# A change to a kernel

A Trainium2 kernel in Tile for eight cores. Each change is traced through the code before it is run; then its result is given, and at the end why.

## The reference

~~~python
import numpy as np
import jax
import jax.numpy as jnp
def _softmax(x, axis=-1):
    return jax.nn.softmax(x, axis=axis)
def _gelu(x):
    return jax.nn.gelu(x, approximate=True)
def _silu(x):
    return jax.nn.silu(x)
def _sigmoid(x):
    return jax.nn.sigmoid(x)
def _layernorm(x, axis=-1, eps=1e-05):
    m = jnp.mean(x, axis=axis, keepdims=True)
    v = jnp.var(x, axis=axis, keepdims=True)
    return (x - m) / jnp.sqrt(v + eps)
def _scatter_add(tgt, idx, src, axis=0):
    return tgt.at[idx].add(src)
def _segment_sum(src, seg, n):
    return jax.ops.segment_sum(src, seg, n)
kernel_name = 'mk_seq_postln_d1_jaxref_r8_f42381'
def setup_float32(seed: int=0):
    np.random.seed(seed)
    _w = jnp.asarray
    def _L0_attn_setup():
        import jax, jax.numpy as jnp
        import numpy as np
        HIDDEN = 512
        NUM_HEADS = 32
        HEAD_DIM = HIDDEN // NUM_HEADS
        def _fp8_roundtrip(x):
            return x.astype(jnp.float8_e4m3fn).astype(jnp.float32)
        key = jax.random.key(0)
        ks = jax.random.split(key, 10)
        B, S = (2, 512)
        hidden_states = jax.random.normal(ks[0], (B, S, HIDDEN), dtype=jnp.float32)
        scale = 0.02
        def lin(kw, kb):
            w = jax.random.normal(kw, (HIDDEN, HIDDEN), dtype=jnp.float32) * scale
            b = jax.random.normal(kb, (HIDDEN,), dtype=jnp.float32) * scale
            return (w, b)
        wq, bq = lin(ks[1], ks[2])
        wk, bk = lin(ks[3], ks[4])
        wv, bv = lin(ks[5], ks[6])
        wl, bl = lin(ks[7], ks[8])
        wq, bq = (_fp8_roundtrip(wq), _fp8_roundtrip(bq))
        wk, bk = (_fp8_roundtrip(wk), _fp8_roundtrip(bk))
        wv, bv = (_fp8_roundtrip(wv), _fp8_roundtrip(bv))
        return {'hidden_states': hidden_states, 'wq': wq, 'bq': bq, 'wk': wk, 'bk': bk, 'wv': wv, 'bv': bv, 'wl': wl, 'bl': bl}
    _L0_attn_in = _L0_attn_setup()
    def _L0_ffn_setup():
        import jax, jax.numpy as jnp
        import numpy as np
        NF4_CODE = jnp.array([-1.0, -0.6961928009986877, -0.5250730514526367, -0.39491748809814453, -0.28444138169288635, -0.18477343022823334, -0.09105003625154495, 0.0, 0.07958029955625534, 0.16093020141124725, 0.24611230194568634, 0.33791524171829224, 0.44070982933044434, 0.5626170039176941, 0.7229568362236023, 1.0], dtype=jnp.float32)
        BLOCKSIZE = 64
        def nf4_quant_dequant(w):
            shape = w.shape
            flat = w.reshape(-1, BLOCKSIZE)
            absmax = jnp.max(jnp.abs(flat), axis=1, keepdims=True)
            normalized = flat / jnp.where(absmax == 0, 1.0, absmax)
            bounds = (NF4_CODE[:-1] + NF4_CODE[1:]) * 0.5
            idx = jnp.searchsorted(bounds, normalized)
            return (NF4_CODE[idx] * absmax).reshape(shape)
        key = jax.random.key(0)
        k1, k2, k3, kx = jax.random.split(key, 4)
        D, H = (512, 1376)
        scale = 0.02
        w1 = jax.random.normal(k1, (H, D), jnp.float32) * scale
        w2 = jax.random.normal(k2, (H, D), jnp.float32) * scale
        w3 = jax.random.normal(k3, (D, H), jnp.float32) * scale
        x = jax.random.normal(kx, (2, 256, D), jnp.float32)
        return {'x': x, 'w1': w1, 'w2': w2, 'w3': w3}
    _L0_ffn_in = _L0_ffn_setup()
    _d = {'L0_attn_hidden_states': _L0_attn_in['hidden_states'], 'L0_attn_wq': _L0_attn_in['wq'], 'L0_attn_bq': _L0_attn_in['bq'], 'L0_attn_wk': _L0_attn_in['wk'], 'L0_attn_bk': _L0_attn_in['bk'], 'L0_attn_wv': _L0_attn_in['wv'], 'L0_attn_bv': _L0_attn_in['bv'], 'L0_attn_wl': _L0_attn_in['wl'], 'L0_attn_bl': _L0_attn_in['bl'], 'L0_ffn_w1': _L0_ffn_in['w1'], 'L0_ffn_w2': _L0_ffn_in['w2'], 'L0_ffn_w3': _L0_ffn_in['w3']}
    _x0 = _d['L0_attn_hidden_states']
    _d['L0_attn_hidden_states'] = jax.random.normal(jax.random.fold_in(jax.random.key(0), 1), (4, 512, 512), dtype=_x0.dtype)
    del _x0
    return _d
def reference_float32(L0_attn_hidden_states, L0_attn_wq, L0_attn_bq, L0_attn_wk, L0_attn_bk, L0_attn_wv, L0_attn_bv, L0_attn_wl, L0_attn_bl, L0_ffn_w1, L0_ffn_w2, L0_ffn_w3):
    def _L0_attn_ref(hidden_states, wq, bq, wk, bk, wv, bv, wl, bl):
        import jax, jax.numpy as jnp
        import numpy as np
        HIDDEN = 512
        NUM_HEADS = 32
        HEAD_DIM = HIDDEN // NUM_HEADS
        def _fp8_roundtrip(x):
            return x.astype(jnp.float8_e4m3fn).astype(jnp.float32)
        B, S, E = hidden_states.shape
        H, D = (NUM_HEADS, HEAD_DIM)
        q = (hidden_states @ wq.T + bq).reshape(B, S, H, D)
        k = (hidden_states @ wk.T + bk).reshape(B, S, H, D)
        v = (hidden_states @ wv.T + bv).reshape(B, S, H, D)
        latent = hidden_states @ wl.T + bl
        scores = jnp.einsum('bshd,bstd->bsht', q, k) / np.sqrt(D).astype(np.float32)
        probs = jax.nn.softmax(scores, axis=-1)
        context = jnp.einsum('bsht,bstd->bshd', probs, v).reshape(B, S, E)
        return context
    def _L0_ffn_ref(x, w1, w2, w3):
        import jax, jax.numpy as jnp
        import numpy as np
        NF4_CODE = jnp.array([-1.0, -0.6961928009986877, -0.5250730514526367, -0.39491748809814453, -0.28444138169288635, -0.18477343022823334, -0.09105003625154495, 0.0, 0.07958029955625534, 0.16093020141124725, 0.24611230194568634, 0.33791524171829224, 0.44070982933044434, 0.5626170039176941, 0.7229568362236023, 1.0], dtype=jnp.float32)
        BLOCKSIZE = 64
        def nf4_quant_dequant(w):
            shape = w.shape
            flat = w.reshape(-1, BLOCKSIZE)
            absmax = jnp.max(jnp.abs(flat), axis=1, keepdims=True)
            normalized = flat / jnp.where(absmax == 0, 1.0, absmax)
            bounds = (NF4_CODE[:-1] + NF4_CODE[1:]) * 0.5
            idx = jnp.searchsorted(bounds, normalized)
            return (NF4_CODE[idx] * absmax).reshape(shape)
        dq1 = nf4_quant_dequant(w1)
        dq2 = nf4_quant_dequant(w2)
        dq3 = nf4_quant_dequant(w3)
        gate = jnp.einsum('bsd,hd->bsh', x, dq1)
        up = jnp.einsum('bsd,hd->bsh', x, dq2)
        h = jax.nn.silu(gate) * up
        return jnp.einsum('bsh,dh->bsd', h, dq3)
    x = L0_attn_hidden_states
    x = _layernorm(x + _L0_attn_ref(x, L0_attn_wq, L0_attn_bq, L0_attn_wk, L0_attn_bk, L0_attn_wv, L0_attn_bv, L0_attn_wl, L0_attn_bl), axis=-1)
    x = _layernorm(x + _L0_ffn_ref(x, L0_ffn_w1, L0_ffn_w2, L0_ffn_w3), axis=-1)
    return x
_drawn_inputs = setup_float32
def setup_float32(seed=0):
    import zlib
    import numpy as np
    out = dict(_drawn_inputs(seed))
    spreads = {}
    factors = {'L0_attn_wq': 3.195,
     'L0_attn_bq': 8.0,
     'L0_attn_wk': 2.993,
     'L0_attn_bk': 8.0,
     'L0_attn_bv': 8.0}
    for name, (base, spread) in spreads.items():
        noise = np.random.default_rng([zlib.crc32(name.encode()), seed]).standard_normal(out[name].shape)
        drawn = base * np.exp(spread * noise) if base else spread * noise
        out[name] = jnp.asarray(drawn.astype(out[name].dtype))
    for name, factor in factors.items():
        out[name] = (out[name] * factor).astype(out[name].dtype)
    return out
def setup_inputs():
    return {k: jnp.asarray(v).astype(jnp.bfloat16) for k, v in setup_float32(0).items()}
def reference(**inputs):
    out = reference_float32(**{k: v.astype(jnp.float32) for k, v in inputs.items()})
    return jax.tree.map(lambda v: v.astype(jnp.bfloat16), out)
~~~

## The kernel

This version passes the check below.

~~~python
import numpy as np
from concourse import mybir
from concourse.libnrt import PhysicalAddress, get_dma_mask_from_physical, logical_to_physical_core_id
from concourse.masks import make_identity
bf = mybir.dt.bfloat16
f32 = mybir.dt.float32
i16 = mybir.dt.int16
A = mybir.AluOpType
F = mybir.ActivationFunctionType
X = mybir.AxisListType.X
NF4 = np.array([-1.0, -0.6961928009986877, -0.5250730514526367, -0.39491748809814453,
                -0.28444138169288635, -0.18477343022823334, -0.09105003625154495, 0.0,
                0.07958029955625534, 0.16093020141124725, 0.24611230194568634,
                0.33791524171829224, 0.44070982933044434, 0.5626170039176941,
                0.7229568362236023, 1.0], dtype=np.float32)
BOUNDS = (NF4[:-1] + NF4[1:]) * np.float32(0.5)
KEY = 32767.0
GROUPS = [list(range(8))]
ACT_A = (3, 6, 9, 12)
ACT_B = (0, 3, 5, 7, 9, 11, 14)
def _bf16(v):
    u = np.array(v, np.float32).view(np.uint32)
    u = (u + 0x7FFF + ((u >> 16) & 1)) & 0xFFFF0000
    return float(u.astype(np.uint32).view(np.float32))
def _steps():
    out = [None] * 15
    at = 0.0
    for k in range(7, 15):
        d = _bf16(float(NF4[k + 1]) - at)
        at += d
        out[k] = (float(BOUNDS[k]) * KEY, A.is_gt, d)
    at = 0.0
    for k in range(6, -1, -1):
        d = _bf16(float(NF4[k]) - at)
        at += d
        out[k] = (float(BOUNDS[k]) * KEY, A.is_le, d)
    return out
def input_shard_spec():
    a = ("core_a", "core_b", "hbm")
    return {
        "L0_attn_hidden_states": (("core_a", "core_b"), "hbm", None),
        "L0_ffn_w1": (None, a),
        "L0_ffn_w2": (None, a),
        "L0_ffn_w3": (a, None),
    }
def kernel(tc, ins, outs):
    nc = tc.nc
    E = mybir.EngineType
    with tc.sbuf_pool(name="cst", bufs=1) as cst, tc.sbuf_pool(name="wk", bufs=2) as wk, \
            tc.sbuf_pool(name="stp", bufs=11) as stp, tc.psum_pool(name="pp", bufs=1) as pp, \
            tc.manual_schedule(engines={E.PE, E.Activation, E.DVE, E.Pool, E.SP}):
        _body(tc, ins, outs, cst, wk, stp, pp)
def _body(tc, ins, outs, cst, wk, stp, pp):
    nc = tc.nc
    E = mybir.EngineType
    V, S, P, T = nc.vector, nc.scalar, nc.gpsimd, nc.tensor
    x = ins["L0_attn_hidden_states"].rearrange("a s c -> (a s) c")
    w1, w2, w3 = ins["L0_ffn_w1"], ins["L0_ffn_w2"], ins["L0_ffn_w3"]
    out = outs[0].rearrange("a s c -> (a s) c")
    steps = _steps()
    def banks(b, n, name, dt=f32):
        return pp.tile([128, n, 512 if dt == f32 else 1024], dt, name=name, offset=2048 * b)
    warm = cst.tile([128, 512], bf, name="warm")
    V.memset(warm[:], 0.0)
    act0 = cst.tile([128, 1], f32, name="act0")
    wa = cst.tile([128, 2, 11, 64], bf, name="wa")
    for i, w in enumerate((w1, w2)):
        nc.sync.dma_start(out=wa[0:125, i, :, :], in_=w[0:1375, :].rearrange("(p t) c -> p t c", t=11))
        nc.scalar.dma_start(out=wa[125:128, i, :, :], in_=w[1375:1376, :].unsqueeze(0).broadcast_to([3, 11, 64]))
    S.activation(act0[:], warm[:, 0:1], F.Exp)
    xT = cst.tile([128, 4, 256], bf, name="xT")
    wqkvT = [cst.tile([128, 4, 512], bf, name=f"w{n}T") for n in "qkv"]
    nc.sync.dma_start_transpose(wqkvT[0][:], ins["L0_attn_wq"][:, :])
    nc.sync.dma_start_transpose(xT[:], x)
    nc.sync.dma_start_transpose(wqkvT[1][:], ins["L0_attn_wk"][:, :])
    nc.sync.dma_start_transpose(wqkvT[2][:], ins["L0_attn_wv"][:, :])
    wb = cst.tile([128, 26, 32], bf, name="wb")
    V.memset(wb[:], 0.0)
    w3f = w3.rearrange("d h -> (d h)").rearrange("(r f) -> r f", f=2752)
    wbf = wb[:].rearrange("p b c -> p (b c)")
    nc.sync.dma_start(out=wbf[0:32, 32:800], in_=w3f[:, 0:768])
    nc.sync.dma_start(out=wbf[32:64, 0:832], in_=w3f[:, 1344:2176])
    nc.sync.dma_start(out=wbf[64:96, 32:672], in_=w3f[:, 768:1408])
    nc.sync.dma_start(out=wbf[96:128, 0:640], in_=w3f[:, 2112:2752])
    xtok = cst.tile([128, 2, 512], bf, name="xtok")
    nc.sync.dma_start(out=xtok[:], in_=x.rearrange("(t p) c -> p t c", p=128))
    ident = cst.tile([128, 128], bf, name="ident")
    make_identity(nc, ident[:])
    bias = cst.tile([128, 3, 512], bf, name="bias")
    for i, n in enumerate("qkv"):
        src = ins[f"L0_attn_b{n}"].rearrange("(a n) -> a n", a=1)
        u = (0, 64, 0)[i]
        nc.gpsimd.dma_start(out=bias[u:u + 33:32, i, :], in_=src.broadcast_to([2, 512]))
    one0 = cst.tile([128, 128], bf, name="one0")
    V.memset(one0[:], 1.0)
    eps = cst.tile([128, 1], f32, name="eps")
    V.memset(eps[:], 1e-5)
    nhalf = cst.tile([128, 1], f32, name="nhalf")
    V.memset(nhalf[:], -0.5)
    thr = cst.tile([128, 15], f32, name="thr")
    scaled = {}
    for k in sorted(set(ACT_A) | set(ACT_B)):
        V.memset(thr[:, k:k + 1], -steps[k][0])
        scaled[k] = cst.tile([128, 128], bf, name=f"sc{k}")
        V.tensor_scalar(scaled[k][:], ident[:], abs(steps[k][2]) * 0.5, None, op0=A.mult)
    base = {name: sum(steps[k][2] * 0.5 for k in ks) for name, ks in (("a", ACT_A), ("b", ACT_B))}
    basea = cst.tile([128, 1], f32, name="basea")
    V.memset(basea[:], base["a"])
    qd = cst.tile([128, 16, 32, 2], bf, name="qd")
    kd = []
    for t in range(2):
        z = cst.tile([128, 16, 32, 2], bf, name=f"kd{t}")
        P.memset(z[:, :, 16 - 16 * t:32 - 16 * t, :].rearrange("p a d b -> p a (d b)"), 0.0)
        kd.append(z)
    v2, v2z = [], []
    for t in range(2):
        z = cst.tile([128, 32, 18], bf, name=f"v2{t}")
        P.memset(z[:, :, 16:18], 1.0)
        v2.append(z)
        v2z.append(cst.tile([128, 32, 4, 18], bf, name=f"v2z{t}"))
    P.memset(v2z[0][:].rearrange("p j c d -> p (j c d)").bitcast(f32), 0.0)
    class Dequant:
        def __init__(self, name, keyf, width, act, matmuls, pool):
            self.name, self.keyf, self.width, self.mm, self.pool = name, keyf, width, matmuls, pool
            self.dve = [k for k in range(15) if k not in act]
            self.act = list(act)
            self.left = 15
            self.begun = None
            self.n = 0
            self.todo = []
        def _acc(self, src, eye):
            self.mm(src, eye, self.n == 0, self.n == self.left - 1)
            self.n += 1
        def step(self, n=1):
            for _ in range(n):
                k = self.dve.pop(0)
                th, op, d = steps[k]
                src = self.pool.tile([128, self.width], bf, name="step" + self.name)
                V.tensor_scalar(src[:], self.keyf, th, d, op0=op, op1=A.mult)
                self.todo.append((src, ident))
        def pool_step(self):
            th, op, d = steps[self.dve.pop(0)]
            src = self.pool.tile([128, self.width], bf, name="step" + self.name)
            self.todo.append((src, ident))
            def half(i):
                c = slice(self.width // 2 * i, self.width // 2 * (i + 1))
                P.tensor_scalar(src[:, c], self.keyf[:, c], th, d, op0=op, op1=A.mult)
            half(0)
            return lambda: half(1)
        def sign(self):
            k = self.act.pop(0)
            src = self.pool.tile([128, self.width], bf, name="step" + self.name)
            S.activation(src[:], self.keyf, F.Sign, bias=thr[:, k:k + 1])
            self.todo.append((src, scaled[k]))
        def sign_half(self):
            if not self.begun:
                k = self.act.pop(0)
                self.begun = (k, self.pool.tile([128, self.width], bf, name="step" + self.name))
                c = slice(0, self.width // 2)
                k, src = self.begun
            else:
                k, src = self.begun
                self.begun = None
                self.todo.append((src, scaled[k]))
                c = slice(self.width // 2, self.width)
            S.activation(src[:, c], self.keyf[:, c], F.Sign, bias=thr[:, k:k + 1])
        def sum(self, n=1):
            for _ in range(n):
                self._acc(*self.todo.pop(0))
    W12 = cst.tile([128, 8, 1376], bf, name="W12")
    W3T = cst.tile([128, 8, 11, 64], bf, name="W3T")
    every = [cst.tile([128, 8, n], bf, name=f"every{i}") for i, n in enumerate((512, 256, 256))]
    pieces = [(1, slice(a, b), h, 1 + h) for a, b, h in ((0, 64, 0), (64, 128, 0), (0, 64, 1), (64, 128, 1))]
    ama = cst.tile([128, 12, 2], bf, name="ama")
    V.memset(ama[:, 11, :], 0.0)
    keya = cst.tile([128, 11, 2, 64], i16, name="keya")
    rca = cst.tile([128, 11, 2], f32, name="rca")
    for w in range(2):
        V.tensor_reduce(ama[:, 0:11, w], wa[:, w], axis=X, op=A.max, apply_absolute_value=True)
    V.tensor_scalar(rca[:], ama[:, 0:11, :], 1.2e-38, None, op0=A.max)
    V.reciprocal(rca[:], rca[:])
    rck = cst.tile([128, 11], f32, name="rck")
    V.tensor_scalar(rck[:], rca[:, :, 1], KEY, None, op0=A.mult)
    P.tensor_tensor(out=keya[:, 0:7, 1, :], in0=wa[:, 1, 0:7], in1=rck[:, 0:7].unsqueeze(2).broadcast_to([128, 7, 64]),
                    op=A.mult)
    for w, t0 in ((0, 0), (1, 7)):
        V.scalar_tensor_tensor(keya[:, t0:11, w, :], wa[:, w, t0:11], KEY,
                               rca[:, t0:11, w].unsqueeze(2).broadcast_to([128, 11 - t0, 64]), op0=A.mult, op1=A.mult)
    xTp = cst.tile([128, 4, 2, 4, 32], bf, name="xTp")
    for n in range(4):
        P.tensor_copy(xTp[:, n], xT[:, n, :].rearrange("p (t j c) -> p t c j", t=2, c=4))
    P.memset(v2z[1][:].rearrange("p j c d -> p (j c d)").bitcast(f32), 0.0)
    for e in every:
        P.memset(e[:, 1:8, :].rearrange("p r f -> p (r f)").bitcast(f32), 0.0)
    D = [banks(i, 1, f"Da{i}")[:, 0] for i in range(4)]
    def mm_a(src, eye, start, stop):
        for j in range(4):
            n = 384 if j < 3 else 256
            for i in range(4):
                p = slice(32 * i, 32 * i + 32)
                T.matmul(D[i][32 * j:32 * j + 32, 0:n], lhsT=eye[p, p], rhs=src[p, 384 * j:384 * j + n],
                         start=start, stop=stop)
    x1s, x1T = [None, None], cst.tile([128, 2, 8, 128], bf, name="x1T")
    def scale_of(st, act=False):
        mv = wk.tile([128, 2], f32, name="mv")
        V.bn_aggr(mv[:], st[:])
        if act:
            rs = wk.tile([128, 1], f32, name="rs")
            S.activation(rs[:], mv[:, 1:2], F.Abs_reciprocal_sqrt, bias=eps[:])
            return mv, rs
        ve = wk.tile([128, 1], f32, name="ve")
        V.tensor_scalar(ve[:], mv[:, 1:2], 1e-5, None, op0=A.add)
        rs = wk.tile([128, 1], f32, name="rs")
        P.tensor_tensor(out=rs[:], in0=ve[:], in1=nhalf[:], op=A.pow)
        return mv, rs
    def layernorm(r, o):
        st = wk.tile([128, 6], f32, name="st")
        V.bn_stats(st[:], r)
        mv, rs = scale_of(st)
        def normalize(act):
            if not act:
                for c in (slice(0, 256), slice(256, 512)):
                    V.tensor_scalar(o[:, c], r[:, c], mv[:, 0:1], rs[:], op0=A.subtract, op1=A.mult)
                return
            nm = wk.tile([128, 1], f32, name="nm")
            V.tensor_scalar(nm[:], mv[:, 0:1], rs[:], -1.0, op0=A.mult, op1=A.mult)
            S.activation(o, r, F.Identity, scale=rs[:], bias=nm[:])
        return normalize
    qT = cst.tile([128, 32, 32], bf, name="qT")
    kz = cst.tile([128, 2, 32, 32], bf, name="kz")
    def turn(dst, src):
        V.transpose(dst.rearrange("p j h -> p (j h)").bitcast(f32).rearrange("p (j a) -> p a j", a=16),
                    src[:].rearrange("p a d b -> p (a d b)").bitcast(f32).rearrange("p (a d) -> p a d", a=16))
    def proj_bias(jobs):
        for ps, n, u in jobs:
            T.matmul(ps, lhsT=one0[u:u + 1, :], rhs=bias[u:u + 1, n, :], start=True, stop=False)
    def proj(ps, n, t):
        for c in range(4):
            l = xT[:, c, 128 * t:128 * t + 128] if n < 2 else xTp[:, c, t].rearrange("p c j -> p (c j)")
            T.matmul(ps, lhsT=l, rhs=wqkvT[n][:, c, :], start=False, stop=(c == 3))
    def evict_qk(ps, z, t):
        S.copy(z[:, :, 16 * t:16 * t + 16, :].rearrange("p a d b -> p a b d"),
               ps.rearrange("p (a b d) -> p a b d", a=16, b=2))
    def evict_v(ps, t):
        vt = wk.tile([128, 512], bf, name="vt")
        S.copy(vt[:], ps)
        return vt
    def turn_v(vt, t):
        V.transpose(v2[t][:].rearrange("p j d -> p (j d)").bitcast(f32).rearrange("p (j d) -> p d j", d=9)[:, 0:8, :],
                    vt[:].bitcast(f32).rearrange("p (t d) -> p d t", d=8))
    def spread_v(t):
        for c in range(4):
            cs = slice(32 * c, 32 * c + 32)
            P.tensor_copy(v2z[t][cs, :, c, :].bitcast(f32), v2[t][cs, :, :].bitcast(f32))
    def scores(sc, groups):
        for m in range(8):
            for c in range(4):
                for g in groups:
                    gs = slice(32 * g, 32 * g + 32)
                    o = sc[g][32 * c:32 * c + 32].rearrange("p (t m s) -> p t m s", t=2, m=8)
                    T.matmul(o[:, :, m, :], lhsT=qT[gs, 4 * m + c, :],
                             rhs=kz[gs, :, 4 * m + c, :], start=(m == 0), stop=False, skip_group_check=True)
    class Attention:
        def __init__(self, t, sc):
            self.t = t
            self.pr = wk.tile([128, 16, 32, 2], bf, name="pr")
            self.mx = [wk.tile([128, 8], bf, name=f"mx{g}") for g in range(4)]
            self.sv = [sc[g][:, 256 * t:256 * t + 256].rearrange("p (m s) -> p m s", s=32) for g in range(4)]
        def rowmax(self, gs=range(4)):
            for g in gs:
                V.tensor_reduce(self.mx[g][:], self.sv[g], axis=X, op=A.max, negate=True)
        def submax(self, gs=range(4)):
            for g in gs:
                T.matmul(self.sv[g], lhsT=ident[:], rhs=self.mx[g][:].unsqueeze(2).broadcast_to([128, 8, 32]),
                         start=False, stop=True, skip_group_check=True)
        def exp(self, gs=range(4)):
            for g in gs:
                S.activation(self.pr[:, 4 * g:4 * g + 4].rearrange("p a s b -> p a b s"),
                             self.sv[g].rearrange("p (a b) s -> p a b s", b=2), F.Exp, scale=0.25)
        def turn_p(self, gs=range(4)):
            if gs[0] == 0:
                self.pT = wk.tile([128, 16, 32, 2], bf, name="pT")
            js = slice(4 * gs[0], 4 * gs[-1] + 4)
            V.transpose(self.pT[:, js].rearrange("p a t b -> p (a t b)").bitcast(f32),
                        self.pr[:, js].rearrange("p a t b -> p (a t b)").bitcast(f32))
        def context(self, most, last):
            self.cx = ((0, 28, most), (28, 32, last))
            for m in range(8):
                for g in range(4):
                    j = 8 * g + m
                    o = most[:, 72 * m:72 * m + 72] if m < 7 else last
                    T.matmul(o[32 * g:32 * g + 32, :], lhsT=self.pT[:, j // 2, :, j % 2],
                             rhs=v2z[self.t][:, j, :, :].rearrange("p c d -> p (c d)"),
                             start=(m in (0, 7)), stop=True, skip_group_check=True)
        def normalize(self):
            rc = wk.tile([128, 32], f32, name="rcs")
            cn = wk.tile([128, 32, 16], bf, name="cn")
            cv = [(slice(a, b), c.rearrange("p (m d) -> p m d", d=18)) for a, b, c in self.cx]
            for k, c in cv:
                V.reciprocal(rc[:, k], c[:, :, 16])
            for k, c in cv:
                V.tensor_tensor(out=cn[:, k], in0=c[:, :, 0:16],
                                in1=rc[:, k].unsqueeze(2).broadcast_to([128, k.stop - k.start, 16]), op=A.mult)
            self.ct = wk.tile([128, 512], bf, name="ct")
            V.transpose(self.ct[:].bitcast(f32).rearrange("p (h d) -> p d h", d=8),
                        cn[:].rearrange("p m d -> p (m d)").bitcast(f32).rearrange("p (j d) -> p d j", d=8))
        def residual(self, b, between=lambda: None):
            t = self.t
            self.r = banks(b, 1, f"res{t}")[:, 0]
            T.matmul(self.r, lhsT=ident[:], rhs=xtok[:, t, :], start=True, stop=False)
            between()
            T.matmul(self.r, lhsT=ident[:], rhs=self.ct[:], start=False, stop=True)
        def residual_pool(self):
            r = cst.tile([128, 512], f32, name="rpool")
            P.tensor_tensor(out=r[:], in0=xtok[:, self.t, :], in1=self.ct[:], op=A.add)
            self.r = r[:]
        def norm(self):
            x1s[self.t] = cst.tile([128, 512], bf, name=f"x1{self.t}")
            self.fin = layernorm(self.r, x1s[self.t][:])
        def turn_x(self, b=0, first=None):
            t = self.t
            for i, copy in enumerate((S.copy, V.tensor_copy)):
                pt = (first if first is not None and i == 0 else banks(b + i, 1, f"ptx{t}{i}", bf)[:, 0, 0:512]).rearrange("p (q k) -> p q k", q=4)
                for q in range(4):
                    for u in range(2):
                        c = 64 * (4 * i + q)
                        T.transpose(pt[64 * u:64 * u + 64, q, :], x1s[t][:, c:c + 64], ident[:])
                copy(x1T[:, t, 4 * i:4 * i + 4], pt)
    hTs = [cst.tile([128, 11, 128], bf, name=f"hT{t}") for t in range(2)]
    HT = ((0, 4), (4, 8), (8, 11), (10, 11))
    def up_mm(t, n, b):
        h0, h1 = HT[n]
        gu = banks(b, 2, f"gu{t}{n}")
        def part(h):
            m = 128 if h < 10 else 96
            cols = slice(128 * (h - h0), 128 * (h - h0) + 128)
            for q in range(8):
                for u in range(2):
                    us = slice(64 * u, 64 * u + 64)
                    T.matmul(gu[0:m, u, cols], lhsT=W12[us, q, 128 * h:128 * h + m], rhs=x1T[us, t, q, :],
                             start=(q == 0), stop=(q == 7))
        return gu, part
    def up_all(t, n, b):
        gu, part = up_mm(t, n, b)
        for h in range(*HT[n]):
            part(h)
        return gu
    def up_act(t, n, gu, only=None):
        h0, h1 = HT[n]
        for a, b2, m in only or (((h0, h1, 128),) if h1 < 11 else ((h0, 10, 128), (10, 11, 96))):
            cs = slice(128 * (a - h0), 128 * (b2 - h0))
            sg = wk.tile([128, 512], bf, name="sg")
            S.activation(sg[0:m, cs], gu[0:m, 0, cs], F.Silu)
            V.tensor_tensor(out=hTs[t][0:m, a:b2, :].rearrange("p h k -> p (h k)"), in0=sg[0:m, cs],
                            in1=gu[0:m, 1, cs], op=A.mult)
    def up_silu(t, n, gu):
        sg = wk.tile([128, 512], bf, name="sg")
        S.activation(sg[:], gu[:, 0, :], F.Silu)
        return sg
    def up_mult(t, n, gu, sg):
        h0, h1 = HT[n]
        V.tensor_tensor(out=hTs[t][:, h0:h1, :].rearrange("p h k -> p (h k)"), in0=sg[:], in1=gu[:, 1, :], op=A.mult)
    def down(t, bs):
        n = 512 // len(bs)
        y = [cst.tile([128, n], bf, name=f"y{t}{i}") for i in range(len(bs))]
        st = wk.tile([128, len(bs), 6], f32, name=f"st{t}")
        po = []
        for i, b in enumerate(bs):
            c = slice(n * i, n * i + n)
            p = banks(b, 1, f"po{t}{i}")[:, 0, 0:n]
            last = t == 1 and i == len(bs) - 1
            if last:
                T.matmul(p, lhsT=ident[:], rhs=x1s[t][:, c], start=True, stop=False)
            for h in range(11):
                m = 128 if h < 10 else 96
                rhs = W3T[0:m, 8 * i // len(bs):8 * (i + 1) // len(bs), h, :]
                T.matmul(p, lhsT=hTs[t][0:m, h, :], rhs=rhs, start=h == 0 and not last, stop=(h == 10))
            if not last:
                r = wk.tile([128, 512], f32, name="rsum")
                V.tensor_tensor(out=r[:, 0:n], in0=p, in1=x1s[t][:, c], op=A.add)
                p = r[:, 0:n]
            po.append(p)
            V.bn_stats(st[:, i, :], p)
        mv, rs = scale_of(st, act=t == 1)
        for i in range(len(bs)):
            V.tensor_scalar(y[i][:], po[i], mv[:, 0:1], rs[:], op0=A.subtract, op1=A.mult)
        return y
    qa = Dequant("a", keya[:].rearrange("p t w c -> p (t w c)"), 1408, ACT_A, mm_a, stp)
    warmup = banks(7, 1, "warmup")[:, 0]
    for _ in range(48):
        T.matmul(warmup[:, 0:144], lhsT=warm[:, 0:128], rhs=warm[:, 0:144], start=True, stop=True)
    ps = [banks(4 + i, 1, f"qk{i}")[:, 0] for i in range(4)]
    proj_bias([(ps[i], i // 2, 32 * i) for i in range(4)])
    for j in range(4):
        for i in range(4):
            p = slice(32 * i, 32 * i + 32)
            T.matmul(D[i][32 * j:32 * j + 32, 384:390], lhsT=ident[p, p],
                     rhs=ama[p, 3 * j:3 * j + 3, :].rearrange("p t w -> p (t w)"), start=True, stop=True)
            if j == 3:
                T.matmul(D[i][96:128, 256:384], lhsT=warm[p, 0:32], rhs=warm[p, 0:128], start=True, stop=True)
    amx = cst.tile([128, 4, 6], bf, name="amx")
    for i in range(4):
        S.copy(amx[:, i, :], D[i][:, 384:390])
    qa.step(2)
    qa.sign()
    qa.step(4)
    proj(ps[0], 0, 0)
    proj(ps[1], 0, 1)
    evict_qk(ps[0], qd, 0)
    evict_qk(ps[1], qd, 1)
    qa.sum(3)
    qa.sign()
    turn(qT[:], qd)
    qa.step(2)
    proj(ps[2], 1, 0)
    qa.sum(7)
    proj(ps[3], 1, 1)
    evict_qk(ps[2], kd[0], 0)
    turn(kz[:, 0], kd[0])
    qa.step(1)
    qa.sign()
    evict_qk(ps[3], kd[1], 1)
    halves = cst.tile([128, 26], bf, name="halves")
    V.tensor_reduce(halves[:], wb[:], axis=X, op=A.max, apply_absolute_value=True)
    amb = cst.tile([128, 26], bf, name="amb")
    V.memset(amb[:], 0.0)
    for i in range(4):
        p = slice(32 * i, 32 * i + 32)
        o, n = (1, 12) if i % 2 == 0 else (0, 13)
        hv = halves[p, o:o + 2 * n].rearrange("p (k j) -> p k j", j=2)
        V.tensor_tensor(out=amb[p, o:o + 2 * n].rearrange("p (k j) -> p k j", j=2),
                        in0=hv[:, :, 0].unsqueeze(2).broadcast_to([32, n, 2]),
                        in1=hv[:, :, 1].unsqueeze(2).broadcast_to([32, n, 2]), op=A.max)
    turn(kz[:, 1], kd[1])
    rcb = cst.tile([128, 26], f32, name="rcb")
    V.tensor_scalar(rcb[:], amb[:], 1.2e-38, None, op0=A.max)
    V.reciprocal(rcb[:], rcb[:])
    amrb = cst.tile([128, 26, 32], bf, name="amrb")
    P.tensor_copy(amrb[:], amb[:].unsqueeze(2).broadcast_to([128, 26, 32]))
    wbn = cst.tile([128, 26, 32], f32, name="wbn")
    P.tensor_tensor(out=wbn[:], in0=wb[:], in1=rcb[:].unsqueeze(2).broadcast_to([128, 26, 32]), op=A.mult)
    qa.sign_half()
    pv = [banks(b, 1, f"v{t}")[:, 0] for t, b in ((0, 4), (1, 7))]
    proj_bias([(pv[0], 2, 0)])
    vt = []
    proj(pv[0], 2, 0)
    vt.append(evict_v(pv[0], 0))
    qa.sign_half()
    proj_bias([(pv[1], 2, 32)])
    proj(pv[1], 2, 1)
    vt.append(evict_v(pv[1], 1))
    qa.step(2)
    sc = [banks(4 + g, 1, f"sc{g}")[:, 0] for g in range(4)]
    scores(sc, (0, 1, 2))
    qa.sum(2)
    scores(sc, (3,))
    a0, a1 = Attention(0, sc), Attention(1, sc)
    turn_v(vt[0], 0)
    spread_v(0)
    keyb = cst.tile([128, 26, 32], i16, name="keyb")
    S.activation(keyb[:].rearrange("p b c -> p (b c)"), wbn[:].rearrange("p b c -> p (b c)"), F.Copy, scale=KEY)
    a0.rowmax()
    a0.submax((0, 1))
    qa.sum(3)
    WIN = [(0, n) for n in range(6)] + [(1, n) for n in range(5)]
    def mm_b(src, eye, start, stop):
        for n in range(6):
            for a in range(2):
                if (a, n) in WIN:
                    p = slice(64 * a, 64 * a + 64)
                    T.matmul(D3[:, a, 64 * n:64 * n + 64], lhsT=src[p, 32 + 128 * n:160 + 128 * n],
                             rhs=eye[p, p], start=start and n == 0, stop=stop, skip_group_check=True)
    qb = Dequant("b", keyb[:].rearrange("p b c -> p (b c)"), 832, ACT_B, mm_b, stp)
    a0.submax((2, 3))
    a0.exp()
    with tc.collective(replica_groups=GROUPS, shared_outs=[W12[:], W3T[:]] + [e[:] for e in every], sems=8) as cc:
        def broadcast(dst, src, n):
            inc = cc.remote_dma_broadcast_einops(dst, src, remote_sem=cc.sems[n], repeat="R p f -> S p R f")
            return lambda: cc.wait_inc(cc.sems[n], inc, acquire=[dst])
        def to_first(jobs):
            for arm in tc.SwitchCoreId([E.Pool]):
                r = arm.logical % 8
                phys = [logical_to_physical_core_id(arm.logical - r + k, arm.node_id_4, trn_type="TRN2") for k in range(8)]
                mask = [get_dma_mask_from_physical(p, phys[0]) for p in phys]
                pa = PhysicalAddress.from_phys(phys[0], node_id=arm.node_id_4)
                for n, e, p, y in jobs:
                    if r:
                        cc.remote_dma(every[e][p, r, :], y[p, :], remote_sem=cc.sems[n], pid=pa.pnc,
                                      routing_id=pa.rid, dma_engine_mask=mask[r])
                    else:
                        cc.wait_inc(cc.sems[n], sum(bin(m).count("1") for m in mask[1:]), acquire=[every[e][p, :, :]])
        m12 = cst.tile([128, 1408], bf, name="m12")
        dq = cst.tile([128, 4, 3, 128], bf, name="dq")
        def scale_a(i):
            V.scalar_tensor_tensor(dq[:, i].rearrange("p t (w c) -> p (t w) c", w=2),
                                   D[i][:, 0:384].rearrange("p (b c) -> p b c", c=64), base["a"],
                                   amx[:, i, :].unsqueeze(2).broadcast_to([128, 6, 64]), op0=A.add, op1=A.mult)
        def scale_a_split(i):
            sh = cst.tile([128, 384], f32, name="sh")
            S.activation(sh[:], D[i][:, 0:384], F.Identity, bias=basea[:])
            P.tensor_tensor(out=dq[:, i].rearrange("p t (w c) -> p (t w) c", w=2),
                            in0=sh[:].rearrange("p (b c) -> p b c", c=64),
                            in1=amx[:, i, :].unsqueeze(2).broadcast_to([128, 6, 64]), op=A.mult)
        def gather_a(e):
            pt = (zero[:, 0:384].bitcast(bf) if e == 0 else banks(2, 1, "pta1", bf)[:, 0, 0:768]).rearrange("p (i j t q) -> p i t j q", i=2, j=4, t=3)
            for i in range(2):
                for t in range(3):
                    T.transpose(pt[:, i, t], dq[:, 2 * e + i, t, :], ident[:])
            S.copy(m12[:, 704 * e:704 * e + 704].rearrange("p (i q u) -> p i u q", i=2, u=11),
                   pt.rearrange("p i t j q -> p i j t q").rearrange("p i j t q -> p i (j t) q")[:, :, 0:11, :])
            n = 704 if e == 0 else 672
            return broadcast(W12[:, :, 704 * e:704 * e + n], m12[:, 704 * e:704 * e + n], e)
        scale_a(0)
        scale_a(1)
        a0.turn_p((0, 1))
        zero = banks(0, 1, "zero")[:, 0]
        def spin(k, n):
            for _ in range(k):
                T.matmul(zero[:, 0:n], lhsT=warm[:, 0:128], rhs=warm[:, 0:n], start=True, stop=True)
        scale_a_split(3)
        g = [gather_a(0)]
        more = qb.pool_step()
        qb.sign()
        a0.turn_p((2, 3))
        scale_a(2)
        a0.context(banks(1, 1, "cx0")[:, 0, 0:504], banks(3, 1, "cl0")[:, 0, 0:72])
        a0.normalize()
        g.append(gather_a(1))
        more()
        for w in g:
            w()
        a1.rowmax((0, 1))
        D3 = banks(2, 2, "Db")
        qb.sign()
        qb.sign()
        spin(18, 4)
        a0.residual(1, lambda: spin(10, 4))
        a1.submax((0, 1))
        pmb = zero[:, 0:384].bitcast(bf)
        for n in range(6):
            T.transpose(pmb[:, 128 * n:128 * n + 128], amrb[:].rearrange("p b c -> p (b c)")[:, 32 + 128 * n:160 + 128 * n],
                        ident[:])
        amTb = cst.tile([128, 12, 64], bf, name="amTb")
        qb.sum(4)
        a1.exp((0, 1))
        a0.norm()
        S.copy(amTb[:].rearrange("p (a n) d -> p a n d", a=2), pmb.rearrange("p (n a d) -> p a n d", a=2, d=64))
        qb.sign()
        a1.rowmax((2, 3))
        a0.fin(False)
        turn_v(vt[1], 1)
        spread_v(1)
        a0.turn_x(first=zero[:, 0:256].bitcast(bf))
        a1.submax((2, 3))
        a1.exp((2, 3))
        qb.step(2)
        a1.turn_p()
        qb.sign()
        qb.sign()
        qb.step(4)
        g00, up = up_mm(0, 0, 4)
        up(0)
        up(1)
        up(2)
        a1.context(sc[2][:, 0:504], sc[3][:, 0:72])
        up(3)
        qb.sum(7)
        a1.normalize()
        qb.sign()
        qb.step(1)
        a1.residual_pool()
        g01, up = up_mm(0, 1, 0)
        qb.sum(4)
        up(4)
        m3 = cst.tile([128, 11, 64], bf, name="m3")
        def scale_b(a):
            k0, k1 = ((0, 6), (6, 11))[a]
            for q in range(2):
                V.scalar_tensor_tensor(m3[:, k0:k1, q::2],
                                       D3[:, a, 0:64 * (k1 - k0)].rearrange("p (k b r) -> p b k r", b=2, r=32)[:, q], base["b"],
                                       amTb[:, k0:k1, 32 * q:32 * q + 32], op0=A.add, op1=A.mult)
        scale_b(0)
        a1.norm()
        scale_b(1)
        sg00 = up_silu(0, 0, g00)
        a1.fin(True)
        broadcast(W3T[:].rearrange("p r t d -> p r (t d)"), m3[:].rearrange("p t d -> p (t d)"), 2)()
        up_mult(0, 0, g00, sg00)
        up(5)
        up(6)
        up(7)
        up_act(0, 1, g01)
        g02, up = up_mm(0, 2, 6)
        up(8)
        up(9)
        a1.turn_x(4)
        up(10)
        up_act(0, 2, g02)
        u0 = up_all(1, 0, 0)
        up_act(1, 0, u0)
        (y0,) = down(0, (2,))
        to_first([(3, 0, slice(0, 128), y0)])
        u1 = up_all(1, 1, 4)
        up_act(1, 1, u1)
        u2, up = up_mm(1, 2, 6)
        up(8)
        up(9)
        up_act(1, 2, u2, only=((8, 10, 128),))
        u3, up = up_mm(1, 3, 0)
        up(10)
        up_act(1, 3, u3, only=((10, 11, 96),))
        S.activation(act0[:], eps[:], F.Abs_reciprocal_sqrt)
        y1 = down(1, (3, 2))
        to_first([(4 + i, e, p, y1[h]) for i, (_, p, h, e) in enumerate(pieces)])
    ov = out.rearrange("(r t p) c -> p r t c", p=128, t=2)
    nc.sync.dma_start(out=ov[:, 0, 0, :], in_=y0[:])
    nc.sync.dma_start(out=ov[:, 1:8, 0, :], in_=every[0][:, 1:8, :])
    for i in range(2):
        nc.scalar.dma_start(out=ov[:, 0, 1, 256 * i:256 * i + 256], in_=y1[i][:])
    for i, (t, p, h, e) in enumerate(pieces):
        (nc.sync, nc.scalar)[i % 2].dma_start(out=ov[p, 1:8, t, 256 * h:256 * h + 256], in_=every[e][p, 1:8, :])
~~~

## The check

Each version is built for the chip and then run in the instruction-level simulator with its race detector on. The run must end, and the outputs must be finite and agree with the reference within bounds. A version can fail by a data race, a semaphore race, a deadlock, NaN or inf, wrong values, a read of memory that it has not written, or a refusal by the build. The simulator fills memory that was never written with NaN and refuses most reads of bytes that still belong to an earlier tile. Tile gives a tile its slot at its first write; tiles of one tag take their slots in the order in which the code first writes them, while other ready work may be reordered; a deadlock over slots is found when the kernel is built. The race detector takes semaphore waits and drains, with what follows from them, as order. Queue order serves between TensorE's matmuls and transposes, except in the row-tile case below; on another engine it does not order a compute instruction's write after an earlier compute instruction's read, whatever the distance. It also counts as data races, when nothing orders them, two engines on one PSUM bank and 32-partition quadrant, reads included; two matmuls from different row tiles of one tiling mode into one bank and quadrant; and two Pool instructions in which different Q7 cores both read or both write the same 16 partitions, the cores being counted from each operand's start partition. A wait on an engine's compute instruction covers its earlier compute instructions. Most reads of SBUF or PSUM bytes last written under another tensor's name are refused, padding included.

## Change 1, to the kernel above

~~~diff
--- before.py
+++ after.py
@@ -253,9 +253,9 @@
             cs = slice(32 * c, 32 * c + 32)
             P.tensor_copy(v2z[t][cs, :, c, :].bitcast(f32), v2[t][cs, :, :].bitcast(f32))
     def scores(sc, groups):
-        for m in range(8):
-            for c in range(4):
-                for g in groups:
+        for g in groups:
+            for m in range(8):
+                for c in range(4):
                     gs = slice(32 * g, 32 * g + 32)
                     o = sc[g][32 * c:32 * c + 32].rearrange("p (t m s) -> p t m s", t=2, m=8)
                     T.matmul(o[:, :, m, :], lhsT=qT[gs, 4 * m + c, :],
@@ -414,8 +414,9 @@
     qa.step(2)
     proj(ps[2], 1, 0)
     qa.sum(7)
+    evict_qk(ps[2], kd[0], 0)
+    pv = [banks(b, 1, f"v{t}")[:, 0] for t, b in ((0, 4), (1, 6))]
     proj(ps[3], 1, 1)
-    evict_qk(ps[2], kd[0], 0)
     turn(kz[:, 0], kd[0])
     qa.step(1)
     qa.sign()
@@ -431,35 +432,33 @@
         V.tensor_tensor(out=amb[p, o:o + 2 * n].rearrange("p (k j) -> p k j", j=2),
                         in0=hv[:, :, 0].unsqueeze(2).broadcast_to([32, n, 2]),
                         in1=hv[:, :, 1].unsqueeze(2).broadcast_to([32, n, 2]), op=A.max)
-    turn(kz[:, 1], kd[1])
     rcb = cst.tile([128, 26], f32, name="rcb")
     V.tensor_scalar(rcb[:], amb[:], 1.2e-38, None, op0=A.max)
     V.reciprocal(rcb[:], rcb[:])
+    turn(kz[:, 1], kd[1])
+    wbn = cst.tile([128, 26, 32], f32, name="wbn")
+    P.tensor_tensor(out=wbn[:], in0=wb[:], in1=rcb[:].unsqueeze(2).broadcast_to([128, 26, 32]), op=A.mult)
     amrb = cst.tile([128, 26, 32], bf, name="amrb")
     P.tensor_copy(amrb[:], amb[:].unsqueeze(2).broadcast_to([128, 26, 32]))
-    wbn = cst.tile([128, 26, 32], f32, name="wbn")
-    P.tensor_tensor(out=wbn[:], in0=wb[:], in1=rcb[:].unsqueeze(2).broadcast_to([128, 26, 32]), op=A.mult)
     qa.sign_half()
-    pv = [banks(b, 1, f"v{t}")[:, 0] for t, b in ((0, 4), (1, 7))]
-    proj_bias([(pv[0], 2, 0)])
+    proj_bias([(pv[0], 2, 0), (pv[1], 2, 32)])
     vt = []
     proj(pv[0], 2, 0)
     vt.append(evict_v(pv[0], 0))
     qa.sign_half()
-    proj_bias([(pv[1], 2, 32)])
     proj(pv[1], 2, 1)
     vt.append(evict_v(pv[1], 1))
     qa.step(2)
     sc = [banks(4 + g, 1, f"sc{g}")[:, 0] for g in range(4)]
-    scores(sc, (0, 1, 2))
+    scores(sc, (0, 1, 3))
     qa.sum(2)
-    scores(sc, (3,))
+    scores(sc, (2,))
     a0, a1 = Attention(0, sc), Attention(1, sc)
+    keyb = cst.tile([128, 26, 32], i16, name="keyb")
+    S.activation(keyb[:].rearrange("p b c -> p (b c)"), wbn[:].rearrange("p b c -> p (b c)"), F.Copy, scale=KEY)
+    a0.rowmax((0, 1, 3, 2))
     turn_v(vt[0], 0)
     spread_v(0)
-    keyb = cst.tile([128, 26, 32], i16, name="keyb")
-    S.activation(keyb[:].rearrange("p b c -> p (b c)"), wbn[:].rearrange("p b c -> p (b c)"), F.Copy, scale=KEY)
-    a0.rowmax()
     a0.submax((0, 1))
     qa.sum(3)
     WIN = [(0, n) for n in range(6)] + [(1, n) for n in range(5)]
@@ -533,7 +532,7 @@
         D3 = banks(2, 2, "Db")
         qb.sign()
         qb.sign()
-        spin(18, 4)
+        spin(5, 4)
         a0.residual(1, lambda: spin(10, 4))
         a1.submax((0, 1))
         pmb = zero[:, 0:384].bitcast(bf)
~~~

### Trace

1. The hunks in order.
 - `scores`: loop nest becomes g, m, c instead of m, c, g; touches `sc[g]` (banks 4 to 7), `qT`, `kz`.
 - `evict_qk(ps[2], kd[0], 0)` is written before `proj(ps[3], 1, 1)`; `pv` is named earlier, and `pv[1]` goes from bank 7 to bank 6.
 - `turn(kz[:, 1], kd[1])` moves behind the two `rcb` instructions; `wbn` moves ahead of `amrb` on Pool.
 - The two value biases are issued together, before `proj(pv[0], 2, 0)`.
 - Scores run for groups 0, 1, 3, then 2; `rowmax` takes 0, 1, 3, 2 and comes ahead of `turn_v`/`spread_v`; `keyb` is written earlier.
 - `spin(18, 4)` becomes `spin(5, 4)` on `zero`, bank 0.

2. Does the new nest in `scores` spoil the accumulation bits? For g=0, m=0, c=0..3 the output is `sc[0][32c:32c+32]`, viewed as t, m, s; each matmul writes 2 x 32 columns with `start=(m == 0)`. The Trainium skill's PSUM page says that such a start clears the whole bank in the written quadrants only. So c=0 clears quadrant 0 of bank 4, c=1 quadrant 1, and so on. At m=1 the columns are new and their bits clear, so the matmul overwrites. At m=7 it is the same. Then g=1 works in bank 5. One start per bank and quadrant, ahead of every other column: the same values as the old nest, and `submax` later finds all bits set.

3. Can two row tiles now meet in one bank? Row tile g is fixed by `gs = slice(32 * g, 32 * g + 32)`, and its bank is `4 + g`. Neighbouring matmuls with one g differ in c, that is in column tile and quadrant. At the change from g=0 to g=1 the row tile changes, but so does the bank. `qa.sum(2)` lies between and uses row tile i only into `D[i]`, banks 0 to 3. No pair of these shares a bank across row tiles.

4. Who holds bank 6 when `pv[1]` first writes it? `ps[2]` is `banks(4 + 2, ...)`, bank 6. Its writers are its bias matmul and `proj(ps[2], 1, 0)`; its only reader is `evict_qk(ps[2], kd[0], 0)` on ScalarE. `banks(...)` for `pv` writes nothing; the first write of `pv[1]` is in `proj_bias([(pv[0], 2, 0), (pv[1], 2, 32)])`. That comes after the eviction in the code, so the release of `ps[2]` covers it. ScalarE reaches that eviction after two earlier evictions and a sign, needing only `proj(ps[2])`, which PE issues long before the value bias. Neither a stale owner nor a circular wait arises. The early eviction itself changes no queue: nothing on ScalarE stood between its two places.

5. Is `proj(ps[3], 1, 1)` disturbed by naming `pv` earlier? `ps[3]` sits in bank 7, and `pv` now takes 4 and 6. Bank 4 held `ps[0]`, evicted before `turn(qT[:], qd)`. Bank 7 is next written by `sc[3]`, behind `evict_qk(ps[3], kd[1], 1)`.

6. Are the two bias matmuls back to back legal? For i=2 the DMA sets `u = 0` and fills rows 0 and 32 of `bias[:, 2, :]`; the jobs use u=0 and u=32. The lhsT slice `one0[u:u + 1, :]` starts at the same partition. They are different row tiles, but write banks 4 and 6. Each bank then gets a full-height `proj` with `start=False`, which adds to the bias; no other start touches bank 6 between, because `proj(pv[0])` writes only bank 4.

7. Does the score order follow the moved bank? `sc[0]` needs `evict_v(pv[0], 0)`, `sc[1]` needs `evict_qk(ps[1], ...)`, `sc[3]` the eviction of `ps[3]`, and `sc[2]` now `evict_v(pv[1], 1)`. All of these are written earlier, on ScalarE, and none waits for a score. The `kz[:, 1]` operand is written by the second `turn`, still ahead of the scores.

8. The VectorE move: `turn(kz[:, 1], kd[1])` reads `kd[1]`, filled by `evict_qk(ps[3], kd[1], 1)` above and the Pool memset. `rcb` reads `amb`, which is complete by then. On Pool `wbn` reads `wb` and `rcb`, both written in earlier lines; `amrb` reads `amb`. Each writes its own `cst` tile, all starting at partition 0 over 128 partitions, so each Q7 core keeps its own partitions.

9. Could swapping Pool work lose a wait that something leaned on? `keyb` waits for `wbn`, and that wait no longer covers `amrb`. The readers of `amrb` are the six transposes into `pmb`, and they name the tile directly, so they carry a dependency of their own. The next Pool work is `spread_v(0)`, with operands at partitions 0, 32, 64, 96 and therefore other cores. It reads `v2[0]` and writes `v2z[0]`; neither `amrb` nor `wbn` touches those bytes. Its order after the memset of `v2z[0]` belongs to tile dependencies, which this change leaves alone.

10. Do `rowmax((0, 1, 3, 2))` and its neighbours collide in PSUM? VectorE reads banks 4, 5, 7, 6, each after every score of that bank. `submax((0, 1))` writes banks 4 and 5 and needs `mx[0]`, `mx[1]`, hence the reads of those banks are over. VectorE may then be in bank 7 or 6. `submax((2, 3))` needs `mx[2]`, now the last reduction, and `mx[3]`. ScalarE's `exp` reads a bank after its `submax`. For t=1, `a1.rowmax((0, 1))` stays behind `a0.turn_p((2, 3))`, which reads `pr` from the `exp` of groups 2 and 3, after those of 0 and 1.

11. Moving `turn_v(vt[0], 0)` behind `rowmax`: could a cycle form? VectorE waits for `scores(sc, (2,))`; PE before it needs `qa.sum(2)`, whose sources precede on VectorE and ScalarE, and `evict_v(pv[1], 1)`. `keyb` needs `wbn`, which needs `rcb`, earlier on VectorE. `v2z[0]` is first needed by `a0.context`, far below. `vt` has two slots and two tiles, and the order of `stepa` tiles is as before. No arrow points back.

12. `spin(5, 4)` writes `zero[:, 0:4]` five times. Does any reader use those values? `pmb` is the next use of `zero`, and its six transposes cover all 768 bf16 columns before `S.copy` reads them. Thirteen matmuls less means less PE activity and no lost wait, since the copy of `gather_a(0)` still gates the first of the five.

13. Weighing: every moved instruction keeps its producers ahead of it, and the accumulation groups keep one start per bank and quadrant. The riskiest new access is the early bias write of `pv[1]` into bank 6; `evict_qk(ps[2], kd[0], 0)`, written ahead of it, closes that. What remains is a small doubt about Pool ordering around `spread_v(0)`, where the bytes are disjoint. The forecast is that the version passes.

Verdict before the run: it passes the check (chance of passing: 91 in 100).

### Result

The version passed the check.

## Why change 1 passed

A near version gave wrong values:

~~~text
AssertionError: relative error 1.744028e-01 > 2e-2
assert 0.17440280343811138 < 0.02
~~~

From that version to this one (the hunks that bear on the fault; 4 others are left out):

~~~diff
--- before.py
+++ after.py
@@ -92,6 +92,4 @@
         u = (0, 64, 0)[i]
         nc.gpsimd.dma_start(out=bias[u:u + 33:32, i, :], in_=src.broadcast_to([2, 512]))
-    biasv = cst.tile([128, 512], bf, name="biasv")
-    nc.gpsimd.dma_start(out=biasv[:], in_=ins["L0_attn_bv"].rearrange("(a n) -> a n", a=1).broadcast_to([128, 512]))
     one0 = cst.tile([128, 128], bf, name="one0")
     V.memset(one0[:], 1.0)
@@ -240,5 +238,5 @@
         for c in range(4):
             l = xT[:, c, 128 * t:128 * t + 128] if n < 2 else xTp[:, c, t].rearrange("p c j -> p (c j)")
-            T.matmul(ps, lhsT=l, rhs=wqkvT[n][:, c, :], start=(n == 2 and c == 0), stop=(c == 3))
+            T.matmul(ps, lhsT=l, rhs=wqkvT[n][:, c, :], start=False, stop=(c == 3))
     def evict_qk(ps, z, t):
         S.copy(z[:, :, 16 * t:16 * t + 16, :].rearrange("p a d b -> p a b d"),
@@ -311,13 +309,9 @@
             self.r = banks(b, 1, f"res{t}")[:, 0]
             T.matmul(self.r, lhsT=ident[:], rhs=xtok[:, t, :], start=True, stop=False)
-            T.matmul(self.r, lhsT=one0[0:1, :], rhs=bias[0:1, 2, :], start=False, stop=False)
             between()
             T.matmul(self.r, lhsT=ident[:], rhs=self.ct[:], start=False, stop=True)
-        def add_bias(self):
-            self.xb = cst.tile([128, 512], f32, name="xb")
-            P.tensor_tensor(out=self.xb[:], in0=xtok[:, self.t, :], in1=biasv[:], op=A.add)
         def residual_pool(self):
-            r = self.xb
-            P.tensor_tensor(out=r[:], in0=self.xb[:], in1=self.ct[:], op=A.add)
+            r = cst.tile([128, 512], f32, name="rpool")
+            P.tensor_tensor(out=r[:], in0=xtok[:, self.t, :], in1=self.ct[:], op=A.add)
             self.r = r[:]
         def norm(self):
@@ -438,14 +433,14 @@
                         in0=hv[:, :, 0].unsqueeze(2).broadcast_to([32, n, 2]),
                         in1=hv[:, :, 1].unsqueeze(2).broadcast_to([32, n, 2]), op=A.max)
-    turn(kz[:, 1], kd[1])
     rcb = cst.tile([128, 26], f32, name="rcb")
     V.tensor_scalar(rcb[:], amb[:], 1.2e-38, None, op0=A.max)
     V.reciprocal(rcb[:], rcb[:])
+    turn(kz[:, 1], kd[1])
+    wbn = cst.tile([128, 26, 32], f32, name="wbn")
+    P.tensor_tensor(out=wbn[:], in0=wb[:], in1=rcb[:].unsqueeze(2).broadcast_to([128, 26, 32]), op=A.mult)
     amrb = cst.tile([128, 26, 32], bf, name="amrb")
     P.tensor_copy(amrb[:], amb[:].unsqueeze(2).broadcast_to([128, 26, 32]))
-    wbn = cst.tile([128, 26, 32], f32, name="wbn")
-    P.tensor_tensor(out=wbn[:], in0=wb[:], in1=rcb[:].unsqueeze(2).broadcast_to([128, 26, 32]), op=A.mult)
     qa.sign_half()
-    pv = [banks(b, 1, f"v{t}")[:, 0] for t, b in ((0, 4), (1, 7))]
+    proj_bias([(pv[0], 2, 0), (pv[1], 2, 32)])
     vt = []
     proj(pv[0], 2, 0)
@@ -555,5 +550,4 @@
         turn_v(vt[1], 1)
         spread_v(1)
-        a1.add_bias()
         a0.turn_x(first=zero[:, 0:256].bitcast(bf))
         a1.submax((2, 3))
~~~

The easiest place to break was the value bias. `proj` uses `start=False` throughout, so `pv[0]` and `pv[1]` hold correct values only if `proj_bias([(pv[0], 2, 0), (pv[1], 2, 32)])` has first written the bias into both banks with `start=True`. That line does so, into bank 4 and into bank 6. `evict_qk(ps[2], kd[0], 0)`, written ahead of it, frees bank 6.

The near version had no such call for the values. It started `pv` at `c == 0` and added the bias after attention instead: `bias[0:1, 2, :]` in `residual` for t=0, and `biasv` through `add_bias` for t=1. That identity needs one bias vector common to everything the softmax averages. The reference averages over heads of one token: `jnp.einsum('bsht,bstd->bshd', probs, v)`, where `v[t]` carries its own 16 entries of `bv`. The right term is the sum over t of `probs[h,t]` times the bias of head t. The near version added the bias of head h. `bv` is also enlarged by 8.0, so the error is large, and the message reports 0.174 against 0.02.

The deciding rule is algebra in the printed reference; no skill page is needed. The other edits printed in that diff are also part of change 1, and the kernel before it, without them, passes.

The trace in hindsight. The forecast was right. Step 6 decided it: both value banks get their bias before an accumulating `proj`, and bank 6 is clear of other starts.

Step 9 is false in "operands at partitions 0, 32, 64, 96 and therefore other cores". Cores are counted from the operand's start, so each of the four 32-partition copies uses the same first two cores.

Step 4 undercounts in "two earlier evictions and a sign". Two signs precede that eviction, one on each side of the two evictions.

Step 12 is false in "`pmb` is the next use of `zero`". The `spin(10, 4)` inside `a0.residual(1, lambda: spin(10, 4))` writes `zero[:, 0:4]` first. It reads nothing back, so the next read is still the `S.copy` of `pmb`, after its six transposes.

Step 13's doubt about Pool ordering around `spread_v(0)` is settled by the pass for the simulator only; a chip run is not run.

To carry over. When a bias is moved past an attention average, check which axis the softmax sums over: with heads averaged inside one token, a value bias that differs by head must be added before the average.
